# A change to a kernel

A Trainium2 kernel in raw Bass. Each change is traced through the code before it is run; then its result is given, and at the end why.

## The inputs

From the reference program:

~~~python
kernel_name = 'mk_adaln_attn_ffn_d1_seqx_r8_47e517'
~~~

The reference program's inputs, by name, type and shape:

~~~text
x: float32 [4, 256, 256]
fside_BxSxS_0: float32 [4, 256, 256]
cond_512: float32 [4, 64]
L0_cond_w: float32 [256]
L0_cond_u: float32 [256]
L0_attn_W_K: float32 [16, 128, 256]
L0_attn_W_Q: float32 [16, 128, 256]
L0_attn_W_V: float32 [16, 128, 256]
L0_attn_W_O: float32 [256, 2048]
L0_cond2_w: float32 [256]
L0_cond2_u: float32 [256]
L0_ffn_gate_w: float32 [8, 256]
L0_ffn_expert_w: float32 [8, 256, 256]
L0_ffn_expert_b: float32 [8, 256]
~~~

## The kernel

This version passes the check below. Parts that the changes do not touch are left out, as marked.

~~~python
import concourse.bass as bass
import concourse.mybir as mybir
from concourse.alu_op_type import AluOpType as ALU
ACT = mybir.ActivationFunctionType
AX = mybir.AxisListType
F32, F32R, F16 = mybir.dt.float32, mybir.dt.float32r, mybir.dt.float16
BF16, U32 = mybir.dt.bfloat16, mybir.dt.uint32
P = 128
B, T, C = 4, 256, 256
TD = 64
H, DH = 16, 128
E = 8
CB = C // P
N = B * T
PAIR = 2 * T
NPAIR = B // 2
GROUPS, GH = 4, 4
HEADS = NPAIR * GH
TB = PAIR // P
# ... lines 20 to 22 left out
SCALE = float(DH) ** -0.5
MASKED = -1e10
LIFT = 2.0 ** 15
PROJ_AHEAD = TB + 2
# ... lines 27 to 38 stand in the diff
            last_pair = group == "last" and p == NPAIR - 1
            step = {"p": p, "h": h, "hd": p * GH + h}
            step["next_qk"] = not (last_pair and h == GH - 1)
            if step["next_qk"]:
                step["q"] = proj
# ... lines 44 to 69 stand in the diff
    return max(e for s in plan if s["p"] == p for _, e in s[kind])
def build(nc, ctx, ap):
    def sb(name, shape, dt):
        return ctx.enter_context(nc.sbuf_tensor(name, shape, dt))
    def sem(name):
        return ctx.enter_context(nc.semaphore(name))
    xT = sb("xT", [P, CB, N], F32)
# ... lines 77 to 85 left out
    iota = sb("iota", [P, E], F32)
    tsum = sb("tsum", [P, B], F32)
    tf = sb("tf", [P, B], F32)
    tdec = sb("tdec", [P, B], F32)
# ... lines 90 to 96 stand in the diff
    y_lo = sb("y_lo", [P, CB, N], F32R)
    raw = sb("raw", [P, 4, CB, GH * DH], F32)
    w_hi = sb("w_hi", [P, 4, CB, GH * DH], F32R)
    w_lo = sb("w_lo", [P, 4, CB, GH * DH], F32R)
    qk_hi = sb("qk_hi", [P, 2, 2, PAIR], F32R)
    qk_lo = sb("qk_lo", [P, 2, 2, PAIR], F32R)
    v_hi = sb("v_hi", [P, NPAIR, TB, GH * DH], F32R)
    v_lo = sb("v_lo", [P, NPAIR, TB, GH * DH], F32R)
    top = sb("top", [P, 2, 2], F32)
    ntop = sb("ntop", [P, 2, 2], F32)
    ssum = sb("ssum", [P, 2, 2], F32)
    ssmall = sb("ssmall", [P, 2, 2], F32)
    rsum = sb("rsum", [P, 2, 2], F32)
    prob = sb("prob", [P, 2, 3 * P], F32)
    prob16 = sb("prob16", [P, 2, 2, 3 * P], F16)
    pT = sb("pT", [P, 2, 2, 4 * P], F32R)
    z_hi = sb("z_hi", [P, GH, PAIR], F32R)
    z_lo = sb("z_lo", [P, GH, PAIR], F32R)
    logit = sb("logit", [P, TB, E], F32)
    best = sb("best", [P, TB, E], F32)
    besti = sb("besti", [P, TB, E], U32)
    bestf = sb("bestf", [P, TB, E], F32)
    gap = sb("gap", [P, TB], F32)
    gw2 = sb("gw2", [P, TB], F32)
    gden = sb("gden", [P, TB], F32)
# ... lines 122 to 128 stand in the diff
    psA = [ps("psA0"), ps("psA1")]
    psS = [ps("psS0"), ps("psS1")]
    psT = [ps("psT0", F16), ps("psT1", F16)]
    psZ = [ps("psZ0"), ps("psZ1")]
    psE = [psZ[0][:, :], psZ[1][:, :], psT[0][:, :].bitcast(F32), psT[1][:, :].bitcast(F32)]
    in_small, in_f0, in_x0, in_f1, in_x1, in_late = (sem(f"in_{n}") for n in ("small", "f0", "x0", "f1", "x1", "late"))
    raw_v, raw_qk, raw_o = sem("raw_v"), sem("raw_qk"), sem("raw_o")
# ... lines 136 to 142 stand in the diff
    wlo_v, wlo_qk, wlo_o = sem("wlo_v"), sem("wlo_qk"), sem("wlo_o")
    projected, proj_hi, proj_lo = sem("projected"), sem("proj_hi"), sem("proj_lo")
    scored, topped, ntopped, exped = sem("scored"), sem("topped"), sem("ntopped"), sem("exped")
    summed, recipd, halved_hi, halved = sem("summed"), sem("recipd"), sem("halved_hi"), sem("halved")
    transposed, pT_ready = sem("transposed"), sem("pT_ready")
    zo_done, z_hi_done, zo_read = sem("zo_done"), sem("z_hi_done"), sem("zo_read")
    e_exp, e_dve, y2f_done, y2hi_done, y2lo_done = (sem(n) for n in ("e_exp", "e_dve", "y2f_done", "y2hi_done", "y2lo_done"))
    logits_done, gate_step, gap_exp, gates_done = (sem(n) for n in ("logits_done", "gate_step", "gap_exp", "gates_done"))
    gT_done, gT_copied, based, base_copied = (sem(n) for n in ("gT_done", "gT_copied", "based", "base_copied"))
    expert_done, expert_half, expert_read, stored = (sem(n) for n in ("expert_done", "expert_half", "expert_read", "stored"))
    block = ctx.enter_context(nc.Block())
    @block.sync
    def _(sp):
# ... lines 156 to 159 left out
        def load(g):
# ... lines 161 to 166 left out
            if g:
                sp.wait_ge(wlo_o, g)
            sp.dma_start(raw[:, SLOT_O], ap["weights"][g, :, SLOT_O]).then_inc(raw_o, 16)
        load(0)
        sp.dma_start(fT[:, :, PAIR:N], ap["fT"][:, :, PAIR:N]).then_inc(in_f1, 16)
        sp.dma_start(xT[:, :, PAIR:N], ap["xT"][:, :, PAIR:N]).then_inc(in_x1, 16)
        sp.dma_start(gate_w[:], ap["gate_w"]).then_inc(in_late, 16)
        sp.dma_start(expert_b[:], ap["expert_b"]).then_inc(in_late, 16)
        for g in range(1, GROUPS + 1):
            load(g)
        for k in range(NPAIR * TB):
# ... lines 178 to 186 stand in the diff
        return t[:, :, bass.ds(b * T, T)] if not isinstance(b, int) else t[:, :, b * T:(b + 1) * T]
    def col(t, b):
        return t[:, bass.ds(b, 1)] if not isinstance(b, int) else t[:, b:b + 1]
# ... lines 190 to 214 stand in the diff
            dve.tensor_scalar(tile(EUK)[:, c], f[:, c], wu[:, 2 * w + 1, c:c + 1], 30.0, ALU.add, ALU.min).then_inc(done, 1)
        yield
        dve.wait_ge(act, a0 + 1)
        for c in range(CB):
            dve.tensor_tensor_scan(tile(DF)[:, c], dec(w, c, b), tile(EK)[:, c], 0.0, ALU.mult, ALU.add).then_inc(done, 1)
        for c in range(CB):
            dve.tensor_tensor_scan(tile(DB)[:, c][:, ::-1], dec(w, c, b), tile(EK)[:, c][:, ::-1], 0.0, ALU.mult, ALU.add).then_inc(done, 1)
        yield
        dve.wait_ge(pool, p0 + 1)
        for c in range(CB):
            dve.tensor_tensor_scan(tile(NF)[:, c], dec(w, c, b), tile(EKV)[:, c], 0.0, ALU.mult, ALU.add).then_inc(done, 1)
        for c in range(CB):
            dve.tensor_tensor_scan(tile(NB)[:, c][:, ::-1], dec(w, c, b), tile(EKV)[:, c][:, ::-1], 0.0, ALU.mult, ALU.add).then_inc(done, 1)
        yield
        dve.wait_ge(done, d0 + 7)
        dve.tensor_tensor(tile(DF), tile(DF), tile(DB), ALU.add).then_inc(done, 1)
        dve.wait_ge(pool, p0 + 2)
        dve.wait_ge(done, d0 + 12)
# ... lines 233 to 246 stand in the diff
        else:
            dve.wait_ge(done, d0 + 13)
            dve.tensor_scalar(cols(den2, b), tile(DF), 1e-8, None, ALU.max).then_inc(done, 1)
            dve.wait_ge(pool, p0 + 5)
# ... lines 251 to 292 stand in the diff
        return lambda t: t[:, SLOT_V if kind == "v" else SLOT_O]
    @block.gpsimd
    def _(pool):
        pool.memset(identf[:], 0.0).then_inc(const_step, 1)
# ... lines 297 to 303 left out
        pool.affine_select(out=negmask[:], in_=negmask[:], compare_op=ALU.is_ge, fill=MASKED, base=0,
                           pattern=[[-1, P]], channel_multiplier=1).then_inc(consts, 1)
        for e in range(E):
            pool.memset(iota[:, e:e + 1], float(e)).then_inc(consts, 1)
        def refill(kind, g, h=None):
            view = weights_of(kind, h)
# ... lines 310 to 329 stand in the diff
        with pool.Fori(1, GROUPS) as g:
            group(g)
        refill("o", GROUPS)
    @block.scalar
    def _(act):
        act.wait_ge(in_small, 32)
        act.activation(ew[:], wu[:, 0:4:2], ACT.Exp).then_inc(pre_act, 1)
        act.wait_ge(pre_act, 1)
        act.activation(ew[:], ew[:], ACT.Exp, scale=-1.0).then_inc(pre_act, 1)
        act.wait_ge(pre_dve, 1)
        act.activation(tf[:], tsum[:], ACT.Exp, scale=-1.0).then_inc(pre_act, 1)
        def refill(kind, g, h=None, freed=None):
            view = weights_of(kind, h)
            landed, hi = {"v": (raw_v, whi_v), "qk": (raw_qk, whi_qk), "o": (raw_o, whi_o)}[kind]
            act.wait_ge(landed, g * 16 + 16)
            if freed is not None:
                act.wait_ge(*freed)
            act.activation(view(w_hi), view(raw), ACT.Copy).then_inc(hi, 1)
        def project_hi(out, i, bank):
            act.wait_ge(projected, i + 1)
# ... lines 350 to 425 stand in the diff
        def copies(p):
            act.wait_ge(gT_done, p + 1)
            act.activation(gatesT[:, p], psS[1][0:E, :], ACT.Copy).then_inc(gT_copied, 1)
            for k in range(2):
# ... lines 430 to 440 stand in the diff
        for b in range(2, 4):
            y2_hi(b)
        gate_exp(1)
        copies(1)
    @block.vector
    def _(dve):
        dve.wait_ge(in_small, 32)
        dve.tensor_reduce(tsum[:], temb[:], AX.X, ALU.add).then_inc(pre_dve, 1)
        dve.wait_ge(pre_act, 3)
        dve.tensor_scalar(tf[:], tf[:], 1.0, None, ALU.add).then_inc(pre_dve, 1)
# ... lines 451 to 453 left out
        dve.tensor_scalar(tdec[:], tf[:], 0.5, 0.5, ALU.mult, ALU.add).then_inc(pre_dve, 1)
        dve.tensor_scalar(tout[:], tf[:], 0.2, 0.8, ALU.mult, ALU.add).then_inc(pre_dve, 1)
        dve.wait_ge(pre_dve, 5)
        for w in range(2):
            for c in range(CB):
                dve.tensor_scalar(decay[:, w, c], tdec[:], ew[:, w, c:c + 1], None, ALU.mult).then_inc(pre_dve, 1)
        dve.memset(pT[:, :, :, 0:P].bitcast(F32), 0.0).then_inc(pre_dve, 1)
        dve.wait_ge(pre_dve, 10)
# ... lines 462 to 510 stand in the diff
                    add_output(1 - s["p"], c, zo_base(g) + i, i % 2)
                for t, i in s["v"]:
# ... lines 513 to 556 stand in the diff
                n[0] += 1
                ins.then_inc(gate_step, 1)
            dve.wait_ge(logits_done, p + 1)
            if p:
                dve.wait_ge(gates_done, p)
            step(dve.tensor_copy(logit[:].rearrange("p t e -> p (t e)"), psS[0][:, p * 256:p * 256 + TB * E]))
            dve.wait_ge(gate_step, n[0])
            for t in range(TB):
                step(dve.max(best[:, t], logit[:, t]))
            dve.wait_ge(gate_step, n[0])
            for t in range(TB):
                step(dve.max_index(besti[:, t], best[:, t], logit[:, t]))
            step(dve.tensor_tensor(gap[:], best[:, :, 1], best[:, :, 0], ALU.subtract))
            dve.wait_ge(gate_step, n[0])
            step(dve.tensor_copy(bestf[:], besti[:]))
            dve.wait_ge(gap_exp, p + 1)
            step(dve.tensor_scalar(gden[:], gw2[:], 1.0, None, ALU.add))
            dve.wait_ge(gate_step, n[0])
            step(dve.reciprocal(gw1[:], gden[:]))
            dve.wait_ge(gate_step, n[0])
            step(dve.tensor_tensor(gw2[:], gw2[:], gw1[:], ALU.mult))
            dve.wait_ge(gate_step, n[0])
            for t in range(TB):
                step(dve.tensor_scalar(gates[:, p, t], iota[:], bestf[:, t, 0:1], gw1[:, t:t + 1], ALU.is_equal, ALU.mult))
                step(dve.tensor_scalar(gsec[:, t], iota[:], bestf[:, t, 1:2], gw2[:, t:t + 1], ALU.is_equal, ALU.mult))
            dve.wait_ge(gate_step, n[0])
            dve.tensor_tensor(gates[:, p], gates[:, p], gsec[:], ALU.add).then_inc(gates_done, 1)
        def add_experts(j):
            p, slot, t = j // (4 * TB), j // TB % 4, j % TB
            a = acc[:, p * TB + t]
            dve.wait_ge(base_copied, 2 * p + t // 2 + 1)
            dve.wait_ge(expert_done, j + 1)
            if slot:
                dve.wait_ge(expert_read, j - TB + 1)
            for e in range(2):
                if e:
                    dve.wait_ge(expert_half, j + 1)
# ... lines 594 to 620 stand in the diff
            n = len(pairs)
            for k, ((ah, al), (bh, bl)) in enumerate(pairs):
                pe.matmul(out, ah, bh, start=start and k == 0, stop=False)
                pe.matmul(out, ah, bl, start=False, stop=False)
                ins = pe.matmul(out, al, bh, start=False, stop=stop and k == n - 1)
            return ins
# ... lines 627 to 641 left out
        def scores(g, k, par):
# ... lines 643 to 645 left out
            for q in range(2):
# ... lines 647 to 651 left out
                ins = pe.matmul(out, qk_lo[:, par, 0, tokens], keys_hi, start=False, stop=True)
            ins.then_inc(scored, 1)
        def transposes(g, k):
            u = k % 2
            pe.wait_ge(halved, 2 * (g * UNITS_GROUP + k + 1))
            if not (isinstance(g, int) and g * UNITS_GROUP + k < 2):
                pe.wait_ge(pT_ready, g * UNITS_GROUP + k - 1)
            for part in range(2):
                for n, c in enumerate((2, 0, 1)):
                    o = (part * 3 + n) * P
                    ins = pe.transpose(psT[u][:, o:o + P], prob16[:, u, part, c * P:(c + 1) * P], ident16[:])
            ins.then_inc(transposed, 1)
# ... lines 664 to 666 left out
        def values(g, k, h, p, i, bank):
            b = k % 2
            zo_free(i)
            pe.wait_ge(pT_ready, g * UNITS_GROUP + k + 1)
            three(psZ[bank][:, 0:T],
                  [(both(v_hi, v_lo, slice(None), p, 2 * b + kb, slice(h * DH, (h + 1) * DH)),
                    (pT[:, b, 0, (1 - kb) * T:(2 - kb) * T], pT[:, b, 1, (1 - kb) * T:(2 - kb) * T]))
                   for kb in range(2)]).then_inc(zo_done, 1)
        def output(c, i, bank):
            zo_free(i)
            pe.wait_ge(zo_read, i - c)
            three(psZ[bank][:], [(both(w_o_hi, w_o_lo, slice(None), h, slice(c * P, (c + 1) * P)),
                                  both(z_hi, z_lo, slice(None), h)) for h in range(GH)]).then_inc(zo_done, 1)
# ... lines 680 to 691 left out
        def group(g, plan):
            for s in plan:
                p, h, par = s["p"], s["h"], s["hd"] % 2
                units = [2 * s["hd"], 2 * s["hd"] + 1]
                first = s["hd"] == 0
# ... lines 697 to 700 left out
                nh, np_ = (h + 1) % GH, (p if h < GH - 1 else 1 - p)
                ng = g if s["hd"] < HEADS - 1 else g + 1
                if s["next_qk"]:
                    pe.wait_ge(wlo_qk, ng * GH + nh + 1)
                    if isinstance(g, int) and g == 0 and p == 0 and h == GH - 1:
# ... lines 706 to 711 stand in the diff
                for t, i in s["v"]:
                    if isinstance(g, int) and g == 0 and p == 0:
                        pe.wait_ge(yhi_done, 3 + t // 2)
# ... lines 715 to 733 stand in the diff
                pe.wait_ge(exped, GROUPS * UNITS_GROUP)
            else:
                pe.wait_ge(gates_done, p)
# ... lines 737 to 745 stand in the diff
                pe.wait_ge(gT_copied, p)
            for t in range(TB):
                ins = pe.transpose(psS[1][0:E, t * P:(t + 1) * P], gates[:, p, t], identf[:])
            ins.then_inc(gT_done, 1)
        def base(p):
            pe.wait_ge(gT_copied, p + 1)
            if p:
                pe.wait_ge(base_copied, 2 * p)
            for k in range(2):
                for tt in range(2):
                    t = 2 * k + tt
                    n = p * PAIR + t * P
                    for c in range(CB):
                        o = psA[k][:, tt * C + c * P:tt * C + (c + 1) * P]
                        pe.matmul(o, gatesT[:, p, t * P:(t + 1) * P], expert_b[:, c * P:(c + 1) * P], start=True, stop=False)
                        ins = pe.matmul(o, xT[:, c, n:n + P], identf[:], start=False, stop=True)
                ins.then_inc(based, 1)
        def experts(j):
            p, slot, t = j // (4 * TB), j // TB % 4, j % TB
            if j >= 4:
                pe.wait_ge(expert_read, j - 3)
            elif j < 2:
                pe.wait_ge(zo_read, ZO_TOTAL + j + 1)
            else:
                pe.wait_ge(pT_ready, GROUPS * UNITS_GROUP)
            if j < 4 * TB:
                if slot == 0:
                    pe.wait_ge(wlo_v, GROUPS + 1)
                elif slot < 3:
                    pe.wait_ge(wlo_qk, (GROUPS + 1) * GH)
                else:
                    pe.wait_ge(wlo_o, GROUPS + 1)
            pe.wait_ge(y2lo_done, 2 * p + t // 2 + 1)
            n = p * PAIR + t * P
            three(psE[j % 4], [(both(y_hi, y_lo, slice(None), c, slice(n, n + P)),
# ... lines 781 to 799 stand in the diff
    def channels_first(a):
        return np.ascontiguousarray(a.reshape(N, CB, P).transpose(2, 1, 0))
    def by_channel(a):
        return a.reshape(a.shape[0], CB, P).transpose(2, 1, 0)
    weights = np.empty((GROUPS + 1, P, 4, CB, GH * DH), np.float32)
# ... lines 805 to 836 left out
~~~

## The check

Each version is built for the chip and then run in the instruction-level simulator with its race detector on. The run must end, and the outputs must be finite and agree with the reference within bounds. A version can fail by a data race, a semaphore race, a deadlock, NaN or inf, wrong values, a read of memory that it has not written, or a refusal by the build. The simulator fills memory that was never written with NaN and refuses most reads of bytes that still belong to an earlier tile.

## Change 1, to the kernel above

~~~diff
--- before.py
+++ after.py
@@ -27,12 +27,12 @@
 PROJ_GROUP = HEADS * 2 + NPAIR * TB
 UNITS_GROUP = HEADS * 2
 ZO_GROUP = UNITS_GROUP + NPAIR * CB
-COND1_DVE, COND1_ACT, COND1_POOL = 17, 3, 5
+COND1_DVE, COND1_ACT, COND1_POOL = 16, 4, 5
 GATE_STEPS = 6 + 4 * TB
 COND2_DVE, COND2_ACT, COND2_POOL = 15, 3, 5
 def head_plan(group):
-    values = {0: [[], [], [0, 1], [2, 3]], 1: [[], [0], [1, 2], [3]]}
-    proj, zo = 0, (CB if group == "first" else 0)
+    values = [[], [], [0, 1], [2, 3]]
+    proj, zo = 0, (2 + CB if group == "first" else 0)
     steps = []
     for p in range(NPAIR):
         for h in range(GH):
@@ -44,26 +44,31 @@
                 proj += 1
             step["v"] = []
             if not last_pair:
-                for t in values[p][h]:
+                for t in values[h]:
                     step["v"].append((t, proj))
                     proj += 1
             if step["next_qk"]:
                 step["k"] = proj
                 proj += 1
             step["o"] = []
-            if h == 0 and not (group == "first" and p == 0):
+            if h == 1 and not (group == "first" and p == 0):
                 for c in range(CB):
                     step["o"].append((c, zo))
                     zo += 1
-            step["z"] = [zo, zo + 1]
-            zo += 2
+            step["prev"] = not (group == "first" and p == 0 and h == 0)
+            step["z"] = [zo, zo + 1] if step["prev"] else []
+            step["prev_h"], step["prev_p"] = (h - 1) % GH, p if h else 1 - p
+            step["prev_units"] = [2 * step["hd"] - 2, 2 * step["hd"] - 1] if step["prev"] else []
+            zo += len(step["z"])
             steps.append(step)
     return steps
 FIRST, MIDDLE, LAST = head_plan("first"), head_plan("middle"), head_plan("last")
 PROJ_TOTAL = PROJ_AHEAD + PROJ_GROUP * (GROUPS - 1) + max(s["k"] for s in LAST if s["next_qk"]) + 1
 def zo_base(g):
-    return ZO_GROUP * g - CB
-ZO_TOTAL = zo_base(GROUPS)
+    return ZO_GROUP * g - 2 - CB
+ZO_UNITS = zo_base(GROUPS)
+ZO_TOTAL = ZO_UNITS + 2
+ZO_X0 = zo_base(GROUPS - 1) + LAST[GH + 1]["o"][-1][1] + 1
 def proj_base(g):
     return PROJ_GROUP * g + PROJ_AHEAD
 def last_event(plan, p, kind):
@@ -90,7 +95,7 @@
     tout = sb("tout", [P, B], F32)
     ew = sb("ew", [P, 2, CB], F32)
     decay = sb("decay", [P, 2, CB, B], F32)
-    tiles = sb("tiles", [P, 9, CB, T], F32)
+    tiles = sb("tiles", [P, 2, 7, CB, T], F32)
     num2 = sb("num2", [P, CB, N], F32)
     den2 = sb("den2", [P, CB, N], F32)
     y_hi = sb("y_hi", [P, CB, N], F32R)
@@ -122,7 +127,7 @@
     gw1 = sb("gw1", [P, TB], F32)
     gsec = sb("gsec", [P, TB, E], F32)
     gates = sb("gates", [P, NPAIR, TB, E], F32)
-    gatesT = sb("gatesT", [E, NPAIR, PAIR], F32)
+    gatesT = tiles[0:E, 0, 2:2 + NPAIR].rearrange("e p c n -> e p (c n)")
     acc = fT[:, :, :].rearrange("p c (k o) -> p (c k) o", o=C)
     def ps(name, dt=F32):
         return ctx.enter_context(nc.psum_tensor(name, [P, 512 if dt == F32 else 1024], dt))
@@ -136,7 +141,7 @@
     consts = sem("consts")
     const_step = sem("const_step")
     pre_dve, pre_act = sem("pre_dve"), sem("pre_act")
-    c1_dve, c1_act, c1_pool = sem("c1_dve"), sem("c1_act"), sem("c1_pool")
+    c1_dve, c1_act, c1_pool = ([sem(f"c1_{n}{k}") for k in range(2)] for n in ("dve", "act", "pool"))
     c2_dve, c2_act, c2_pool = sem("c2_dve"), sem("c2_act"), sem("c2_pool")
     yhi_done, ylo_done = sem("yhi_done"), sem("ylo_done")
     whi_v, whi_qk, whi_o = sem("whi_v"), sem("whi_qk"), sem("whi_o")
@@ -178,9 +183,8 @@
             sp.wait_ge(expert_read, (k // TB) * 4 * TB + 3 * TB + k % TB + 1)
             sp.dma_start(ap["out"][k * P:(k + 1) * P, :], acc[:, k, :]).then_inc(stored, 16)
         sp.wait_ge(stored, 16 * NPAIR * TB)
-    EK, EUK, EKV, DN, DF, DB, NF, NB, EX = range(9)
-    def tile(k):
-        return tiles[:, k]
+    EK, EUK, EKV, DF, DB, NF, NB = range(7)
+    VCOPY = tiles[:, 1, 6]
     def keys(b):
         return fT[:, :, bass.ds(b * T, T)] if not isinstance(b, int) else fT[:, :, b * T:(b + 1) * T]
     def cols(t, b):
@@ -190,25 +194,30 @@
     def dec(w, c, b):
         d = decay[:, w, c]
         return (d[:, bass.ds(b, 1)] if not isinstance(b, int) else d[:, b:b + 1]).to_broadcast([P, T])
+    def steps_of(b, w):
+        if w == 0:
+            k = b % 2
+            n = b // 2
+            return (lambda i: tiles[:, k, i]), (c1_dve[k], c1_act[k], c1_pool[k]), (n * COND1_DVE, n * COND1_ACT, n * COND1_POOL)
+        return (lambda i: tiles[:, 0, i]), (c2_dve, c2_act, c2_pool), (b * COND2_DVE, b * COND2_ACT, b * COND2_POOL)
     def cond_dve(dve, b, w):
-        done, act, pool = (c1_dve, c1_act, c1_pool) if w == 0 else (c2_dve, c2_act, c2_pool)
-        nd, na, npool = (COND1_DVE, COND1_ACT, COND1_POOL) if w == 0 else (COND2_DVE, COND2_ACT, COND2_POOL)
-        d0, a0, p0 = b * nd, b * na, b * npool
+        tile, (done, act, pool), (d0, a0, p0) = steps_of(b, w)
         f = keys(b)
-        if w == 0 and b > 0:
+        if w == 0 and b >= 2:
             dve.wait_ge(done, d0)
             dve.wait_ge(act, a0)
             dve.wait_ge(pool, p0)
-            dve.wait_ge(yhi_done, b)
-            dve.wait_ge(ylo_done, b)
+            dve.wait_ge(yhi_done, b - 1)
+            dve.wait_ge(ylo_done, b - 1)
         if w == 1:
-            dve.wait_ge(c1_dve, B * COND1_DVE)
+            dve.wait_ge(c1_dve[0], 2 * COND1_DVE)
+            dve.wait_ge(c1_dve[1], 2 * COND1_DVE)
             dve.wait_ge(yhi_done, B)
             dve.wait_ge(ylo_done, B)
             if not isinstance(b, int) or b > 0:
                 dve.wait_ge(done, d0)
                 dve.wait_ge(pool, p0)
-        if isinstance(b, int) and w == 0:
+        if w == 0:
             dve.wait_ge(in_f0 if b < 2 else in_f1, 16)
         dve.tensor_scalar(tile(EK), f, 30.0, None, ALU.min).then_inc(done, 1)
         for c in range(CB):
@@ -233,14 +242,13 @@
         dve.tensor_tensor(tile(DF), tile(DF), tile(EUK), ALU.add).then_inc(done, 1)
         yield
         if w == 0:
-            dve.wait_ge(act, a0 + 3)
-            dve.tensor_scalar(tile(EX), tile(EX), 1.0, None, ALU.add).then_inc(done, 1)
+            dve.wait_ge(act, a0 + 4)
+            dve.wait_ge(done, d0 + 13)
+            dve.scalar_tensor_tensor(tile(DF), tile(DF), 1e-8, tile(EK), ALU.max, ALU.mult).then_inc(done, 1)
             dve.wait_ge(done, d0 + 14)
-            dve.scalar_tensor_tensor(tile(DF), tile(DF), 1e-8, tile(EX), ALU.max, ALU.mult).then_inc(done, 1)
-            dve.wait_ge(done, d0 + 15)
             dve.reciprocal(tile(DB), tile(DF)).then_inc(done, 1)
             yield
-            dve.wait_ge(done, d0 + 16)
+            dve.wait_ge(done, d0 + 15)
             dve.wait_ge(pool, p0 + 5)
             dve.scalar_tensor_tensor(tile(NB), tile(NF), col(tout, b), tile(DB), ALU.mult, ALU.mult).then_inc(done, 1)
             yield
@@ -251,42 +259,50 @@
             dve.tensor_scalar(cols(num2, b), tile(NF), col(tout, b), None, ALU.mult).then_inc(done, 1)
             yield
     def cond_act(act, b, w):
-        dve, done = (c1_dve, c1_act) if w == 0 else (c2_dve, c2_act)
-        d0 = b * (COND1_DVE if w == 0 else COND2_DVE)
+        tile, (dve, done, pool), (d0, a0, p0) = steps_of(b, w)
         act.wait_ge(dve, d0 + 1)
         act.activation(tile(EK), tile(EK), ACT.Exp).then_inc(done, 1)
         if w == 1:
-            act.activation(tile(EX), keys(b), ACT.Copy).then_inc(done, 1)
+            act.activation(VCOPY, keys(b), ACT.Copy).then_inc(done, 1)
         act.wait_ge(dve, d0 + 3)
         act.activation(tile(EUK), tile(EUK), ACT.Exp).then_inc(done, 1)
+        yield
         if w == 0:
             act.wait_ge(in_x0 if b < 2 else in_x1, 16)
-            act.activation(tile(EX), cols(xT, b), ACT.Exp, scale=-1.0).then_inc(done, 1)
-        yield
-        if w == 0:
+            act.wait_ge(dve, d0 + 7)
+            act.wait_ge(pool, p0 + 2)
+            act.activation(tile(EK), cols(xT, b), ACT.Exp, scale=-1.0).then_inc(done, 1)
+            act.wait_ge(done, a0 + 3)
+            act.activation(tile(EK), tile(EK), ACT.Copy, bias=1.0).then_inc(done, 1)
+            yield
             act.wait_ge(dve, d0 + COND1_DVE)
             act.activation(cols(y_hi, b), tile(NB), ACT.Copy).then_inc(yhi_done, 1)
             yield
     def cond_pool(pool, b, w):
-        dve, act, done = (c1_dve, c1_act, c1_pool) if w == 0 else (c2_dve, c2_act, c2_pool)
-        nd, na, npool = (COND1_DVE, COND1_ACT, COND1_POOL) if w == 0 else (COND2_DVE, COND2_ACT, COND2_POOL)
-        d0, a0, p0 = b * nd, b * na, b * npool
-        f = keys(b) if w == 0 else tile(EX)
+        tile, (dve, act, done), (d0, a0, p0) = steps_of(b, w)
+        f = keys(b) if w == 0 else VCOPY
         if w == 1:
             pool.wait_ge(act, a0 + 2)
         pool.wait_ge(act, a0 + 1)
         pool.tensor_tensor(tile(EKV), tile(EK), f, ALU.mult).then_inc(done, 1)
         pool.wait_ge(act, a0 + 2 + w)
         pool.tensor_tensor(tile(EUK), tile(EUK), tile(EK), ALU.subtract).then_inc(done, 1)
-        pool.wait_ge(done, p0 + 2)
-        pool.tensor_tensor(tile(DN), tile(EUK), f, ALU.mult).then_inc(done, 1)
+        yield
         pool.wait_ge(dve, d0 + 11)
         pool.tensor_tensor(tile(NF), tile(NF), tile(NB), ALU.add).then_inc(done, 1)
+        pool.wait_ge(done, p0 + 2)
+        pool.tensor_tensor(tile(EKV), tile(EUK), f, ALU.mult).then_inc(done, 1)
         pool.wait_ge(done, p0 + 4)
-        pool.tensor_tensor(tile(NF), tile(NF), tile(DN), ALU.add).then_inc(done, 1)
+        pool.tensor_tensor(tile(NF), tile(NF), tile(EKV), ALU.add).then_inc(done, 1)
+        yield
         if w == 0:
             pool.wait_ge(yhi_done, b + 1)
             pool.tensor_tensor(cols(y_lo, b), tile(NB), cols(y_hi, b).bitcast(F32), ALU.subtract).then_inc(ylo_done, 1)
+            yield
+    def y2_tile(b):
+        return tiles[:, 1, b if b < 2 else b + 2]
+    def y2_full(b):
+        return tiles[:, 1, b + 2] if b < 2 else tiles[:, 0, b - 2]
     def weights_of(kind, h=None):
         if kind == "qk":
             return lambda t: t[:, SLOT_Q:SLOT_K + 1, :, h * DH:(h + 1) * DH]
@@ -310,20 +326,32 @@
             hi, lo = {"v": (whi_v, wlo_v), "qk": (whi_qk, wlo_qk), "o": (whi_o, wlo_o)}[kind]
             pool.wait_ge(hi, (g * GH + h if kind == "qk" else g) + 1)
             pool.tensor_tensor(view(w_lo), view(raw), view(w_hi).bitcast(F32), ALU.subtract).then_inc(lo, 1)
-        cond_pool(pool, 0, 0)
-        cond_pool(pool, 1, 0)
+        c = [cond_pool(pool, b, 0) for b in range(B)]
+        next(c[0])
+        next(c[1])
         refill("v", 0)
-        for h in range(GH):
+        next(c[0])
+        next(c[0])
+        next(c[1])
+        refill("qk", 0, 0)
+        next(c[1])
+        for h in range(1, GH):
             refill("qk", 0, h)
         def group(g):
             if isinstance(g, int) and g == 0:
-                cond_pool(pool, 2, 0)
-                cond_pool(pool, 3, 0)
+                for b in (2, 3):
+                    for _ in c[b]:
+                        pass
+            else:
+                for _ in cond_pool(pool, g, 1):
+                    pass
             refill("o", g)
             refill("v", g + 1)
             refill("qk", g + 1, 0)
             refill("qk", g + 1, 1)
-            cond_pool(pool, g, 1)
+            if isinstance(g, int) and g == 0:
+                for _ in cond_pool(pool, 0, 1):
+                    pass
             refill("qk", g + 1, 2)
             refill("qk", g + 1, 3)
         group(0)
@@ -350,76 +378,91 @@
             act.activation(out, psA[bank][:], ACT.Copy).then_inc(proj_hi, 1)
         c = [cond_act(act, b, 0) for b in range(B)]
         next(c[0])
+        next(c[1])
         refill("v", 0)
         next(c[0])
+        refill("qk", 0, 0)
         next(c[1])
-        for h in range(GH):
+        for h in range(1, GH):
             refill("qk", 0, h)
+        next(c[0])
         refill("o", 0)
         next(c[1])
         for t in range(TB):
             project_hi(v_hi[:, 0, t], t, t % 2)
         project_hi(qk_hi[:, 0, 0], TB, 0)
         project_hi(qk_hi[:, 0, 1], TB + 1, 1)
+        def transposed_copy(g, k):
+            act.wait_ge(transposed, g * UNITS_GROUP + k + 1)
+            act.activation(pT[:, k % 2, :, P:4 * P], psT[k % 2][:, 0:6 * P].rearrange("p (a n) -> p a n", a=2),
+                           ACT.Copy).then_inc(pT_ready, 1)
+        def z_high(h, k, i):
+            act.wait_ge(zo_done, i + 1)
+            act.activation(z_hi[:, h, (k % 2) * T:(k % 2) * T + T], psZ[k % 2][:, 0:T], ACT.Copy,
+                           scale=1.0 / LIFT).then_inc(z_hi_done, 1)
         def group(g, plan, extra):
             for s in plan:
                 hd, par = s["hd"], (s["hd"] + 1) % 2
-                units = [2 * hd, 2 * hd + 1]
-                for k in units:
-                    act.wait_ge(ntopped, g * UNITS_GROUP + k + 1)
-                    act.activation(prob[:, k % 2, 0:P], psS[k % 2][:, 0:P], ACT.Exp, scale=SCALE,
-                                   bias=ntop[:, k % 2, 0:1], accum_out=ssum[:, k % 2, 0:1])
-                    act.activation(prob[:, k % 2, P:3 * P], psS[k % 2][:, 2 * P:4 * P], ACT.Exp, scale=SCALE,
-                                   bias=ntop[:, k % 2, 1:2], accum_out=ssum[:, k % 2, 1:2]).then_inc(exped, 1)
+                act.wait_ge(ntopped, g * HEADS + hd + 1)
+                for k in (0, 1):
+                    act.activation(prob[:, k, 0:P], psS[k][:, 0:P], ACT.Exp, scale=SCALE,
+                                   bias=ntop[:, k, 0:1], accum_out=ssum[:, k, 0:1])
+                    act.activation(prob[:, k, P:3 * P], psS[k][:, 2 * P:4 * P], ACT.Exp, scale=SCALE,
+                                   bias=ntop[:, k, 1:2], accum_out=ssum[:, k, 1:2]).then_inc(exped, 1)
                 if s["next_qk"]:
                     project_hi(qk_hi[:, par, 0], proj_base(g) + s["q"], s["q"] % 2)
+                for k in s["prev_units"]:
+                    transposed_copy(g, k)
                 for f in extra.get((s["p"], s["h"], "a"), ()):
                     f()
                 for t, i in s["v"]:
                     project_hi(v_hi[:, 1 - s["p"], t], proj_base(g) + i, i % 2)
-                for k in units:
-                    act.wait_ge(transposed, g * UNITS_GROUP + k + 1)
-                    act.activation(pT[:, k % 2, :, P:4 * P],
-                                   psT[k % 2][:, 0:6 * P].rearrange("p (a n) -> p a n", a=2),
-                                   ACT.Copy).then_inc(pT_ready, 1)
                 if s["next_qk"]:
                     project_hi(qk_hi[:, par, 1], proj_base(g) + s["k"], s["k"] % 2)
-                for k, i in zip(units, s["z"]):
-                    act.wait_ge(zo_done, zo_base(g) + i + 1)
-                    act.activation(z_hi[:, s["h"], (k % 2) * T:(k % 2) * T + T], psZ[i % 2][:, 0:T], ACT.Copy,
-                                   scale=1.0 / LIFT).then_inc(z_hi_done, 1)
+                for k, i in zip(s["prev_units"], s["z"]):
+                    z_high(s["prev_h"], k, zo_base(g) + i)
                 for f in extra.get((s["p"], s["h"], "c"), ()):
                     f()
         def extras(g, plan):
+            first = isinstance(g, int) and g == 0
             c2 = cond_act(act, g, 1)
             out = {
                 (1, 0, "a"): [lambda: refill("v", g + 1, freed=(projected, proj_base(g) + last_event(plan, 0, "v") + 1))],
-                (1, 0, "c"): [lambda: refill("qk", g + 1, 0, (projected, proj_base(g) + plan[3]["k"] + 1)),
-                              lambda: next(c2)],
-                (1, 1, "c"): [lambda: refill("qk", g + 1, 1, (projected, proj_base(g) + plan[4]["k"] + 1))],
-                (1, 2, "c"): [lambda: refill("qk", g + 1, 2, (projected, proj_base(g) + plan[5]["k"] + 1))],
+                (1, 0, "c"): [lambda: refill("qk", g + 1, 0, (projected, proj_base(g) + plan[3]["k"] + 1))],
+                (1, 1, "a"): [lambda: refill("qk", g + 1, 1, (projected, proj_base(g) + plan[4]["k"] + 1))],
+                (1, 2, "a"): [lambda: refill("qk", g + 1, 2, (projected, proj_base(g) + plan[5]["k"] + 1))],
                 (1, 3, "a"): [lambda: refill("qk", g + 1, 3, (projected, proj_base(g) + plan[6]["k"] + 1))],
             }
-            if isinstance(g, int) and g == 0:
-                out[(0, 0, "a")] = [lambda: next(c[2])]
-                out[(0, 1, "c")] = [lambda: next(c[2]), lambda: next(c[3])]
+            if first:
+                out[(0, 0, "a")] = [lambda: next(c[2]), lambda: next(c[3])]
+                out[(0, 0, "c")] = [lambda: next(c[2])]
+                out[(0, 1, "a")] = [lambda: next(c[3])]
+                out[(0, 1, "c")] = [lambda: next(c[2])]
                 out[(0, 2, "c")] = [lambda: next(c[3])]
+                out[(1, 1, "c")] = [lambda: next(c2)]
             else:
-                out[(0, 1, "a")] = [lambda: refill("o", g, freed=(zo_done, zo_base(g) + CB))]
+                out[(0, 0, "c")] = [lambda: next(c2)]
+                out[(0, 2, "a")] = [lambda: refill("o", g, freed=(zo_done, zo_base(g) + MIDDLE[1]["o"][-1][1] + 1))]
+            if plan is LAST:
+                out[(1, 1, "c")] = [lambda: y2_exp(0), lambda: y2_exp(1)]
+                out[(1, 3, "c")] = [lambda: y2_hi(0), lambda: y2_hi(1)]
             return out
+        def y2_exp(b):
+            act.wait_ge(zo_read, ZO_X0 if b < 2 else ZO_TOTAL + CB)
+            act.wait_ge(c2_dve, B * COND2_DVE)
+            act.activation(y2_tile(b), cols(xT, b), ACT.Exp, scale=-1.0).then_inc(e_exp, 1)
+        def y2_hi(b):
+            act.wait_ge(y2f_done, b + 1)
+            act.wait_ge(projected, proj_base(GROUPS - 1) + LAST[2]["k"] + 1 if b < 2 else PROJ_TOTAL)
+            act.activation(cols(y_hi, b), y2_full(b), ACT.Copy).then_inc(y2hi_done, 1)
         group(0, FIRST, extras(0, FIRST))
         with act.Fori(1, GROUPS - 1) as g:
             group(g, MIDDLE, extras(g, MIDDLE))
         group(GROUPS - 1, LAST, extras(GROUPS - 1, LAST))
-        refill("o", GROUPS, freed=(zo_done, ZO_TOTAL + CB))
-        def y2_exp(b):
-            act.wait_ge(zo_read, ZO_TOTAL - UNITS_GROUP // 2 if b < 2 else ZO_TOTAL + CB)
-            act.wait_ge(c2_dve, B * COND2_DVE)
-            act.activation(tile(b), cols(xT, b), ACT.Exp, scale=-1.0).then_inc(e_exp, 1)
-        def y2_hi(b):
-            act.wait_ge(y2f_done, b + 1)
-            act.wait_ge(projected, PROJ_TOTAL)
-            act.activation(cols(y_hi, b), tile(4 + b), ACT.Copy).then_inc(y2hi_done, 1)
+        for k in (-2, -1):
+            transposed_copy(GROUPS, k)
+        for k in (0, 1):
+            z_high(GH - 1, k, ZO_UNITS + k)
         def gate_exp(p):
             act.wait_ge(gate_step, p * GATE_STEPS + 2 + 2 * TB)
             act.activation(gw2[:], gap[:], ACT.Exp).then_inc(gap_exp, 1)
@@ -430,11 +473,8 @@
                 act.wait_ge(based, 2 * p + k + 1)
                 act.activation(acc[:, p * TB + 2 * k:p * TB + 2 * k + 2],
                                psA[k][:].rearrange("p (a n) -> p a n", a=2), ACT.Copy).then_inc(base_copied, 1)
-        for b in range(2):
-            y2_exp(b)
-        for b in range(2):
-            y2_hi(b)
         gate_exp(0)
+        refill("o", GROUPS, freed=(zo_done, ZO_TOTAL + CB))
         for b in range(2, 4):
             y2_exp(b)
         copies(0)
@@ -462,49 +502,57 @@
         def project_lo(out, hi, i, bank):
             dve.wait_ge(proj_hi, i + 1)
             dve.tensor_tensor(out, psA[bank][:], hi.bitcast(F32), ALU.subtract).then_inc(proj_lo, 1)
-        for b in range(2):
-            for _ in cond_dve(dve, b, 0):
-                pass
+        c = [cond_dve(dve, b, 0) for b in range(B)]
+        for b in (0, 1, 0, 1, 0, 0, 0, 1, 0, 1, 1, 1):
+            next(c[b])
         for t in range(TB):
             project_lo(v_lo[:, 0, t], v_hi[:, 0, t], t, t % 2)
         for j in range(2):
             project_lo(qk_lo[:, 0, j], qk_hi[:, 0, j], TB + j, j)
-        def maxima(g, k):
-            dve.wait_ge(scored, g * UNITS_GROUP + k + 1)
-            dve.tensor_reduce(top[:, k % 2, 0:1], psS[k % 2][:, 0:P], AX.X, ALU.max).then_inc(topped, 1)
-            dve.tensor_reduce(top[:, k % 2, 1:2], psS[k % 2][:, 2 * P:4 * P], AX.X, ALU.max).then_inc(topped, 1)
-            dve.wait_ge(topped, 2 * (g * UNITS_GROUP + k + 1))
-            dve.tensor_scalar(ntop[:, k % 2], top[:, k % 2], -SCALE, None, ALU.mult).then_inc(ntopped, 1)
-        def normalize(g, k):
-            n = g * UNITS_GROUP + k + 1
-            u = k % 2
-            dve.wait_ge(exped, n)
-            dve.tensor_scalar(ssmall[:, u], ssum[:, u], 1.0 / LIFT, None, ALU.mult).then_inc(summed, 1)
+        def maxima(g, hd):
+            for k in (0, 1):
+                dve.wait_ge(scored, g * UNITS_GROUP + 2 * hd + k + 1)
+                dve.tensor_reduce(top[:, k, 0:1], psS[k][:, 0:P], AX.X, ALU.max).then_inc(topped, 1)
+                dve.tensor_reduce(top[:, k, 1:2], psS[k][:, 2 * P:4 * P], AX.X, ALU.max).then_inc(topped, 1)
+            dve.wait_ge(topped, 4 * (g * HEADS + hd + 1))
+            dve.tensor_scalar(ntop[:], top[:], -SCALE, None, ALU.mult).then_inc(ntopped, 1)
+        def sums(g, hd):
+            n = g * HEADS + hd + 1
+            dve.wait_ge(exped, 2 * n)
+            dve.tensor_scalar(ssmall[:], ssum[:], 1.0 / LIFT, None, ALU.mult).then_inc(summed, 1)
             dve.wait_ge(summed, n)
-            dve.reciprocal(rsum[:, u], ssmall[:, u]).then_inc(recipd, 1)
-            dve.wait_ge(recipd, n)
-            parts = [(slice(0, P), rsum[:, u, 0:1]), (slice(P, 3 * P), rsum[:, u, 1:2])]
+            dve.reciprocal(rsum[:], ssmall[:]).then_inc(recipd, 1)
+        def normalize(g, hd, k):
+            n = g * UNITS_GROUP + 2 * hd + k
+            if k == 0:
+                dve.wait_ge(recipd, g * HEADS + hd + 1)
+            if not (isinstance(g, int) and g == 0 and hd == 0):
+                dve.wait_ge(transposed, n - 1)
+            parts = [(slice(0, P), rsum[:, k, 0:1]), (slice(P, 3 * P), rsum[:, k, 1:2])]
             for c, r in parts:
-                dve.tensor_scalar(prob16[:, u, 0, c], prob[:, u, c], r, None, ALU.mult).then_inc(halved_hi, 1)
-            dve.wait_ge(halved_hi, 2 * n)
+                dve.tensor_scalar(prob16[:, k, 0, c], prob[:, k, c], r, None, ALU.mult).then_inc(halved_hi, 1)
+            dve.wait_ge(halved_hi, 2 * n + 2)
             for c, r in parts:
-                dve.scalar_tensor_tensor(prob16[:, u, 1, c], prob[:, u, c], r, prob16[:, u, 0, c],
+                dve.scalar_tensor_tensor(prob16[:, k, 1, c], prob[:, k, c], r, prob16[:, k, 0, c],
                                          ALU.mult, ALU.subtract).then_inc(halved, 1)
         def add_output(p, c, i, bank):
             dve.wait_ge(zo_done, i + 1)
             dve.wait_ge(zo_read, i)
             x = xT[:, c, p * PAIR:(p + 1) * PAIR]
             dve.tensor_tensor(x, psZ[bank][:], x, ALU.add).then_inc(zo_read, 1)
+        def z_low(h, g, k, i):
+            dve.wait_ge(z_hi_done, g * UNITS_GROUP + k + 1)
+            z = (slice(None), h, slice((k % 2) * T, (k % 2) * T + T))
+            dve.scalar_tensor_tensor(z_lo[z], psZ[i % 2][:, 0:T], 1.0 / LIFT, z_hi[z].bitcast(F32),
+                                     ALU.mult, ALU.subtract).then_inc(zo_read, 1)
         def group(g, plan, extra):
             for s in plan:
                 hd, par = s["hd"], (s["hd"] + 1) % 2
-                units = [2 * hd, 2 * hd + 1]
-                for k in units:
-                    maxima(g, k)
-                normalize(g, units[0])
+                maxima(g, hd)
                 if s["next_qk"]:
                     project_lo(qk_lo[:, par, 0], qk_hi[:, par, 0], proj_base(g) + s["q"], s["q"] % 2)
-                normalize(g, units[1])
+                sums(g, hd)
+                normalize(g, hd, 0)
                 for f in extra.get((s["p"], s["h"], "a"), ()):
                     f()
                 for c, i in s["o"]:
@@ -513,44 +561,44 @@
                     project_lo(v_lo[:, 1 - s["p"], t], v_hi[:, 1 - s["p"], t], proj_base(g) + i, i % 2)
                 if s["next_qk"]:
                     project_lo(qk_lo[:, par, 1], qk_hi[:, par, 1], proj_base(g) + s["k"], s["k"] % 2)
-                for k, i in zip(units, s["z"]):
-                    dve.wait_ge(z_hi_done, g * UNITS_GROUP + k + 1)
-                    z = (slice(None), s["h"], slice((k % 2) * T, (k % 2) * T + T))
-                    dve.scalar_tensor_tensor(z_lo[z], psZ[i % 2][:, 0:T], 1.0 / LIFT, z_hi[z].bitcast(F32),
-                                             ALU.mult, ALU.subtract).then_inc(zo_read, 1)
+                normalize(g, hd, 1)
+                for k, i in zip(s["prev_units"], s["z"]):
+                    z_low(s["prev_h"], g, k, zo_base(g) + i)
                 for f in extra.get((s["p"], s["h"], "c"), ()):
                     f()
-        def extras(g):
+        def extras(g, plan):
             c2 = cond_dve(dve, g, 1)
             n2 = lambda: next(c2)
-            out = {(1, 0, "a"): [n2], (1, 1, "a"): [n2], (1, 1, "c"): [n2], (1, 2, "a"): [n2], (1, 2, "c"): [n2]}
             if isinstance(g, int) and g == 0:
-                c = [cond_dve(dve, b, 0) for b in (2, 3)]
-                n0, n1 = lambda: next(c[0]), lambda: next(c[1])
-                out[(0, 0, "a")] = [n0]
-                out[(0, 0, "c")] = [n0, n0, n0]
-                out[(0, 1, "a")] = [n0]
-                out[(0, 1, "c")] = [n0, n1]
-                out[(0, 2, "a")] = [n1, n1]
-                out[(0, 2, "c")] = [n1, n1, n1]
+                n0, n1 = lambda: next(c[2]), lambda: next(c[3])
+                out = {(0, 0, "a"): [n0, n1], (0, 0, "c"): [n0, n0, n0], (0, 1, "a"): [n1, n0], (0, 1, "c"): [n0, n1],
+                       (0, 2, "a"): [n1, n1], (0, 2, "c"): [n1],
+                       (1, 1, "a"): [n2], (1, 1, "c"): [n2], (1, 2, "a"): [n2], (1, 2, "c"): [n2], (1, 3, "c"): [n2]}
+            else:
+                out = {(0, 0, "a"): [n2], (0, 1, "a"): [n2], (0, 1, "c"): [n2], (0, 2, "c"): [n2], (0, 3, "c"): [n2]}
+            if plan is LAST:
+                out[(1, 2, "a")] = [lambda: y2_first(0)]
+                out[(1, 2, "c")] = [lambda: y2_second(0), lambda: y2_first(1)]
+                out[(1, 3, "a")] = [lambda: y2_second(1)]
+                out[(1, 3, "c")] = [lambda: y2_lo(0), lambda: y2_lo(1)]
             return out
-        group(0, FIRST, extras(0))
-        with dve.Fori(1, GROUPS - 1) as g:
-            group(g, MIDDLE, extras(g))
-        group(GROUPS - 1, LAST, extras(GROUPS - 1))
-        for c in range(CB):
-            add_output(1, c, ZO_TOTAL + c, c % 2)
         def y2_first(b):
             dve.wait_ge(e_exp, b + 1)
-            dve.scalar_tensor_tensor(tile(b), tile(b), 1.0, cols(den2, b), ALU.add, ALU.mult).then_inc(e_dve, 1)
+            dve.scalar_tensor_tensor(y2_tile(b), y2_tile(b), 1.0, cols(den2, b), ALU.add, ALU.mult).then_inc(e_dve, 1)
             dve.wait_ge(e_dve, 2 * b + 1)
-            dve.reciprocal(tile(b), tile(b)).then_inc(e_dve, 1)
+            dve.reciprocal(y2_tile(b), y2_tile(b)).then_inc(e_dve, 1)
         def y2_second(b):
             dve.wait_ge(e_dve, 2 * b + 2)
-            dve.tensor_tensor(tile(4 + b), tile(b), cols(num2, b), ALU.mult).then_inc(y2f_done, 1)
+            dve.tensor_tensor(y2_full(b), y2_tile(b), cols(num2, b), ALU.mult).then_inc(y2f_done, 1)
         def y2_lo(b):
             dve.wait_ge(y2hi_done, b + 1)
-            dve.tensor_tensor(cols(y_lo, b), tile(4 + b), cols(y_hi, b).bitcast(F32), ALU.subtract).then_inc(y2lo_done, 1)
+            dve.tensor_tensor(cols(y_lo, b), y2_full(b), cols(y_hi, b).bitcast(F32), ALU.subtract).then_inc(y2lo_done, 1)
+        group(0, FIRST, extras(0, FIRST))
+        with dve.Fori(1, GROUPS - 1) as g:
+            group(g, MIDDLE, extras(g, MIDDLE))
+        group(GROUPS - 1, LAST, extras(GROUPS - 1, LAST))
+        for k in (0, 1):
+            z_low(GH - 1, GROUPS, k - 2, ZO_UNITS + k)
         def gate(p):
             n = [p * GATE_STEPS]
             def step(ins):
@@ -594,27 +642,15 @@
                 ins = dve.scalar_tensor_tensor(a, psE[j % 4][:, e * C:(e + 1) * C], gates[:, p, t, 2 * slot + e:2 * slot + e + 1],
                                                a, ALU.mult, ALU.add)
                 ins.then_inc(expert_read if e else expert_half, 1)
-        for b in range(2):
-            y2_first(b)
-            y2_second(b)
-        for b in range(2):
-            y2_lo(b)
         gate(0)
-        for j in range(4 * TB):
+        for c in range(CB):
+            add_output(1, c, ZO_TOTAL + c, c % 2)
+        work = {2: [lambda: y2_first(2)], 5: [lambda: y2_second(2), lambda: y2_first(3)],
+                8: [lambda: y2_second(3), lambda: y2_lo(2)], 9: [lambda: y2_lo(3)], 13: [lambda: gate(1)]}
+        for j in range(8 * TB):
             add_experts(j)
-            if j == 2:
-                y2_first(2)
-            if j == 5:
-                y2_second(2)
-                y2_first(3)
-            if j == 8:
-                y2_second(3)
-                y2_lo(2)
-            if j == 10:
-                y2_lo(3)
-        gate(1)
-        for j in range(4 * TB, 8 * TB):
-            add_experts(j)
+            for f in work.get(j, ()):
+                f()
     @block.tensor
     def _(pe):
         def three(out, pairs, start=True, stop=True):
@@ -706,6 +742,8 @@
                         pe.wait_ge(yhi_done, 4)
                         pe.wait_ge(ylo_done, 4)
                     project_qk(0, nh, np_, proj_base(g) + s["q"], s["q"] % 2)
+                for k in s["prev_units"]:
+                    transposes(g, k)
                 for c, i in s["o"]:
                     pe.wait_ge(wlo_o, g + (1 if p == 1 else 0))
                     output(c, zo_base(g) + i, i % 2)
@@ -715,19 +753,16 @@
                         pe.wait_ge(ylo_done, 3 + t // 2)
                     pe.wait_ge(wlo_v, g + 1 + p)
                     project_v(t, 1 - p, proj_base(g) + i, i % 2)
-                for k in units:
-                    transposes(g, k)
                 if s["next_qk"]:
                     project_qk(1, nh, np_, proj_base(g) + s["k"], s["k"] % 2)
-                for k, i in zip(units, s["z"]):
-                    values(g, k, h, p, zo_base(g) + i, i % 2)
+                for k, i in zip(s["prev_units"], s["z"]):
+                    values(g, k, s["prev_h"], s["prev_p"], zo_base(g) + i, i % 2)
         group(0, FIRST)
         with pe.Fori(1, GROUPS - 1) as g:
             group(g, MIDDLE)
         group(GROUPS - 1, LAST)
-        for c in range(CB):
-            pe.wait_ge(wlo_o, GROUPS)
-            output(c, ZO_TOTAL + c, c % 2)
+        for k in (-2, -1):
+            transposes(GROUPS, k)
         def logits(p):
             pe.wait_ge(y2f_done, 2 * p + 2)
             if p == 0:
@@ -737,9 +772,15 @@
             for t in range(TB):
                 for c in range(CB):
                     k = (t % 2) * P
-                    ins = pe.matmul(psS[0][:, p * 256 + t * E:p * 256 + (t + 1) * E], tile(4 + 2 * p + t // 2)[:, c, k:k + P],
+                    ins = pe.matmul(psS[0][:, p * 256 + t * E:p * 256 + (t + 1) * E], y2_full(2 * p + t // 2)[:, c, k:k + P],
                                     gate_w[:, c], start=c == 0, stop=c == CB - 1)
             ins.then_inc(logits_done, 1)
+        def last_head():
+            for k in (0, 1):
+                values(GROUPS, k - 2, GH - 1, 1, ZO_UNITS + k, k)
+            pe.wait_ge(wlo_o, GROUPS)
+            for c in range(CB):
+                output(c, ZO_TOTAL + c, c % 2)
         def gates_turn(p):
             pe.wait_ge(gates_done, p + 1)
             if p:
@@ -781,19 +822,19 @@
                                 both(w_hi, w_lo, slice(None), EXPERT_SLOTS[slot], c)) for c in range(CB)]).then_inc(expert_done, 1)
         pe.wait_ge(in_late, 32)
         logits(0)
+        last_head()
         experts(0)
+        gates_turn(0)
         experts(1)
-        gates_turn(0)
-        experts(2)
         base(0)
-        for j in range(3, 4 * TB):
+        for j in range(2, 8 * TB):
             experts(j)
-            if j == 4 * TB - 4:
+            if j == 12:
                 logits(1)
-        gates_turn(1)
-        base(1)
-        for j in range(4 * TB, 8 * TB):
-            experts(j)
+            if j == 4 * TB + 1:
+                gates_turn(1)
+            if j == 4 * TB + 2:
+                base(1)
     return None
 def lay_out(inputs):
     import numpy as np
~~~

### Trace

1. The hunks in order.
- Constants and `head_plan`: `COND1_*` become 16, 4, 5; values and transposes run one head late (`prev_units`); outputs move to h == 1; `ZO_*` shift.
- Buffers: `tiles` becomes `[P, 2, 7, CB, T]`; `gatesT` becomes a view of set 0, slots 2 and 3.
- Semaphores: `c1_*` split in two by b % 2.
- `steps_of`, `cond_dve`, `cond_act`, `cond_pool`: DN and EX go; EK and EKV are reused; there are new yields.
- gpsimd: prologue interleaved; b = 2, 3 drained in order; group order changed.
- scalar: new `extras`, `transposed_copy`, `z_high`; y2 moved into LAST.
- vector: per-head `maxima` and `sums`, new `normalize` and `z_low`; new `extras` and tail.
- tensor: transposes and values delayed; new `last_head`; tail reordered.

2. Counts. With w = 0 DVE issues EK (1), EUK (2, 3), DF (4, 5), DB (6, 7), NF and NB (8 to 11), two adds (12, 13), then 14, 15, 16. That equals 16. ScalarE issues EK, EUK, exp, copy: 4. Pool issues EKV, EUK, NF, EKV, NF: 5. With w = 1 DVE reaches 15. FIRST's plan starts at zo = 4 with base −4, and 16 events end it at 20, so `zo_base(1)` = 16 joins. `ZO_UNITS` = 76, `ZO_TOTAL` = 78. All agree.

3. Do the reused tiles race? EK is overwritten after `act.wait_ge(dve, d0 + 7)` and `act.wait_ge(pool, p0 + 2)`; its readers are the D scans (by 7) and Pool's two operations (by 2). EKV is overwritten after `pool.wait_ge(dve, d0 + 11)`, past both N scans. The in-place Copy waits for `a0 + 3`. For b = 2, DVE waits for 16, 4 and 5 on set 0 and for `yhi_done`, `ylo_done` at 1, which covers NB's readers. Closed. `bias=1.0` on a Copy is an immediate; the Trainium skill allows immediates for bias.

4. Does the prologue run through? DVE's list (0,1,0,1,0,0,0,1,0,1,1,1) has six of each, the six yields. ScalarE takes c[0] and c[1] to stage 1, then refill v, c[0] to stage 2, refill qk 0, c[1] to stage 2. Pool does the first stage of both before `refill("v", 0)`, so `p0 + 2` is reached before ScalarE's stage 2 needs it. Pool's c[0] stage 3 waits for `yhi_done` ≥ 1; ScalarE's third `next(c[0])` needs DVE's sixth stage, which needs Pool's 5, given in stage 2. No cycle for b = 0, 1; `yhi_done` ends at 2.

5. Does the same hold for b = 2 and 3 in group 0? Pool runs:
`for b in (2, 3): for _ in c[b]: pass`
so all three stages of c[2] precede anything of c[3]. Stage 3 of c[2] begins with `pool.wait_ge(yhi_done, b + 1)`, that is `yhi_done` ≥ 3. Only `cond_act`'s third stage increments `yhi_done`.

6. ScalarE's schedule in FIRST: `(0, 0, "a")` takes c[2] and c[3] to stage 1; `(0, 0, "c")` takes c[2] to stage 2; `(0, 1, "a")` is `next(c[3])`, stage 2; `(0, 1, "c")` is `next(c[2])`, stage 3. In `group` the "a" list is traced before the v, k and z work and the "c" list of the same head.

7. What does `(0, 1, "a")` wait for? For b = 3, k = 1 and n = 1, so d0 = 16 and p0 = 5. Stage 2 has `act.wait_ge(dve, d0 + 7)` = `c1_dve[1]` ≥ 23 and `act.wait_ge(pool, p0 + 2)` = `c1_pool[1]` ≥ 7. b = 1 left `c1_pool[1]` at 5. The missing two come from Pool's c[3] stage 1 (EKV, then EUK).
- That stage sits behind y_lo(2) on Pool's queue, which waits for `yhi_done` ≥ 3.
- The third `yhi_done` is y_hi(2), ScalarE's `(0, 1, "c")`, behind the instruction now waiting for 7.
The Trainium skill gives each engine its own instruction stream, with strict FIFO for ScalarE, so a later activation does not pass a blocked one.

8. Can another increment break the cycle? `c1_pool[1]` is incremented only by odd b with w = 0: b = 1 (five, spent) and b = 3. `yhi_done` comes only from `cond_act`: two by then. Could Pool have begun c[3] earlier? Its prologue calls only `next(c[0])` and `next(c[1])`. Could DVE help? Its `(0, 1, "a")` list `[n1, n0]` advances DVE alone and raises neither semaphore. The cycle does not depend on timing: ScalarE waits for Pool, Pool waits for ScalarE.

9. Attention, briefly. `topped` gets four per head, matching `4 * (g * HEADS + hd + 1)`. `normalize` waits for `transposed` ≥ n − 1, the previous unit of the same k, before rewriting `prob16`. `halved` gets two per unit and `transposes` waits for `2 * (n + 1)`. The indices −2 and −1 give parity 0 and 1 in Python. v is rewritten from h == 2 on, while the delayed last values run at the next pair's h == 0. These close; the `exped` wait inside `scores` is on left-out lines.

10. `z_low` selects `psZ[i % 2]` and receives `zo_base(g) + i`, where g is a loop register in MIDDLE. Can a list take that index? `values` and `add_output` pass the bank separately, which makes this suspect: if the expression does not fold to a Python integer, the build stops here. Its remainder is always a constant, as 20·g − 6 + 2 is even. The builder's handling is not shown, so it remains a secondary risk.

11. Tail aliases. `gatesT` takes set 0 slots 2, 3; `y2_full(2)` and `(3)` take set 0 slots 0, 1; `y2_tile` takes set 1 slots 0, 1, 4, 5; `y2_full(0)` and `(1)` take set 1 slots 2, 3. These are disjoint, and `y2_exp` waits for `c2_dve` ≥ 60, past the last w = 1 work. The view is 2 × 512 columns on 8 partitions, as before. Tiles grow from 9 to 14 slots, 10 KiB per partition, less the dropped 4 KiB; the full total cannot be formed with declarations left out.

12. Weighing: the certain fault is the cycle at head (0, 1) of group 0. ScalarE stands at `c1_pool[1]` ≥ 7 and Pool at `yhi_done` ≥ 3; DVE and TensorE soon wait behind them. It is met on every schedule, before any tail code. The register index in `z_low` could stop the build earlier, but only through builder behaviour that is not shown. The forecast is a deadlock.

Verdict before the run: it deadlocks (chance of passing: 4 in 100).

### Result

The version deadlocked.

~~~text
DeadlockException: Deadlock detected!
simulate(): machine quiescent with 36 timeline(s) still parked — deadlock:
  core 0 I-1246: parked on SemWait { wait: SyncWait { sync_type: semaphore, id: 131, ant_name: Some("proj_hi"), wait_mode: sem_ge_imm, wait_value: Some(10), wait_reg: None }, receive_overhead_ns: 7 }
  core 0 I-176: parked on SemWait { wait: SyncWait { sync_type: semaphore, id: 122, ant_name: Some("yhi_done"), wait_mode: sem_ge_imm, wait_value: Some(3), wait_reg: None }, receive_overhead_ns: 35 }
[cut]
~~~

## Trying a fix

Steps 5 to 8 found this fault. `yhi_done` ≥ 3 is Pool's wait for y_lo(2); `proj_hi` ≥ 10 is VectorE's k wait in head (0, 1), behind the blocked ScalarE. The other waits are cut. Pool must run c[3] stage 1 before c[2] stage 3.

~~~diff
--- before.py
+++ after.py
@@ -340,7 +340,6 @@
         def group(g):
             if isinstance(g, int) and g == 0:
-                for b in (2, 3):
-                    for _ in c[b]:
-                        pass
+                for b in (2, 3, 2, 2, 3, 3):
+                    next(c[b])
             else:
                 for _ in cond_pool(pool, g, 1):
~~~

Each generator still takes its three stages, in the order the prologue uses for 0 and 1. c[3] stage 1 raises `c1_pool[1]` to 7 and needs only work from the (0, 0) "a" lists, so ScalarE reaches y_hi(2). Counts and buffers stay the same. Stage 2 of c[3] follows y_lo(2), and VectorE needs it only at (0, 2, "c"). A second fault in the later groups or the tail, never reached before, is the main risk; a pass is expected. Chance of passing: 87 in 100.

The patched version passed the check.

The pass confirms the cycle and shows that nothing behind it fails in this check; a chip did not run the patched version. The patch cures the fault. It gives up no part of the change and adds no wait: y_lo(2) still precedes stage 2 of c[3] on Pool, as it did before. The later Pool groups drain one generator at a time and need no mending.

## Why change 1 failed

The deciding rule is that a wait at the head of an in-order queue holds everything behind it, and no later instruction passes it. It comes from the code's waits plus the Trainium skill's strict FIFO queues. A chip would hang too, by that rule; not run there. Before the change, ScalarE's `(0, 1, "c")` list issued y_hi(2) ahead of every stage of c[3], and `cond_act`, which wrote exp(−x) to EX, a tile of its own, held no wait on Pool, so draining c[2] first did no harm.

The trace in hindsight. Steps 5 to 8 decided it, and they hold. The run settles step 10's doubt: the program was built and reached the simulator, and the patched version leaves `z_low` as it was. It also keeps the aliases of step 11. Step 9 left the `exped` wait in `scores` to left-out lines, and step 11 could not form the space total; the build accepted it, and the patched version passed with both.

To carry over. When staged generators are interleaved differently on two engines, walk both in-order queues stage by stage: here Pool's last stage of one batch needed a ScalarE result queued behind a wait for Pool's first stage of the next batch.
